# A change to a kernel

A Trainium2 kernel in raw Bass. Each change is traced through the code before it is run; then its result is given, and at the end why.

## The inputs

The reference program's inputs, by name, type and shape:

~~~text
x: float32 [12500, 32]
src: int32 [412500]
dst: int32 [412500]
edge_type_86: int32 [412500]
L0_gnn_attn_w: float32 [64]
L1_gnn_weight: float32 [16, 32, 32]
L1_gnn_w_comp: float32 [86, 16]
L1_gnn_self_loop_weight: float32 [32, 32]
L1_gnn_A1_w: float32 [32, 32]
L1_gnn_A1_b: float32 [32]
L1_gnn_A2_w: float32 [32, 32]
L1_gnn_A2_b: float32 [32]
L1_gnn_rel_emb: float32 [86, 32]
~~~

## The kernel

This version passes the check below. Parts that the changes do not touch are left out, as marked.

~~~python
from contextlib import ExitStack
import concourse.bass as bass
from concourse import mybir
fp32 = mybir.dt.float32
bf16 = mybir.dt.bfloat16
u32 = mybir.dt.uint32
ALU = mybir.AluOpType
ACT = mybir.ActivationFunctionType
AX = mybir.AxisListType
P = 128
N, D, E = 12500, 32, 412500
RELS, BASES = 86, 16
J = 98
NP = P * J
K = 62
GROUPS = 52
T = K * GROUPS
EP = P * T
EB = 512
NEB = EP // EB
SB = 14
SH = SB // 2
# ... lines 23 to 25 left out
KT = T - GROUPS1 * K1
NB = 4
QUADS = GROUPS // NB
F0 = D + 2
W0 = D + 2
R8 = 16
RP = -(-RELS // R8)
SLOTS = RP * R8
# ... lines 34 to 36 left out
STORED = (RP - 1) * W1 + M1 + (RELS - (RP - 1) * R8) * D
CN = 3 * D + SLOTS
CHUNKS = 7
TB = 3
JQ = J // CHUNKS
WC = RELS * D + CN
PB = 512 // D
BIG = 1.0e38
FAR = 4.0e6
SLOPE = 0.01
EPS = 1e-5
assert 2 * (GROUPS - NB + 1) == J and PB == R8 and GROUPS1 % 2 == 0 and 0 < KT < K1
assert E <= EP and T * (P - 1) < E and N <= NP and EP % EB == 0 and J % SB == 0
class Order:
    def __init__(self, engine, sem):
        self.engine, self.sem, self.count = engine, sem, 0
    def done(self, ins):
        ins.then_inc(self.sem, 1)
        self.count += 1
        self.engine.wait_ge(self.sem, self.count)
def build(nc, x, src, dst, etype, attn_w, weight, w_comp, self_w, a1_w, a1_b, a2_w, a2_b, rel_emb, out):
    def dram(name, shape, dt=fp32):
        return nc.dram_tensor(name, shape, dt, kind="Internal").ap()
# ... lines 60 to 65 left out
    feat0_d = dram("layer0_rows", (NP, F0))
# ... lines 67 to 73 left out
    with ExitStack() as ctx:
        def sb(name, shape, dt=fp32):
            return ctx.enter_context(nc.sbuf_tensor(name, shape, dt))
        def sem(name):
            return ctx.enter_context(nc.semaphore(name))
        cont = sb("same_dst_as_before", [P, T])
        xt = sb("x_nodes", [P, J, D])
        h = sb("h_nodes", [P, J, D])
        agg = sb("aggregate_nodes", [P, J, W0])
# ... lines 83 to 96 left out
        ident = sb("identity", [P, P])
# ... lines 98 to 109 left out
        idx = sb("edge_row_index", [P, NB, K], u32)
# ... lines 111 to 113 left out
        cbase_u = sb("chunk_base_u", [P, 1], u32)
        prev, cnt, full, thr, cbase, cedge, y0init, mnew, mcar, e1, e2, cneg = (one[:, i:i + 1] for i in range(12))
        ylast = sb("last_y_hat", [P, D])
        rel_u = sb("slot_u", [P, R8], u32)
        slots = sb("slot", [P, R8])
        rel = sb("relation_of_edge", [P, 2, K1], u32)
        crow = sb("carry_row", [P, 2 * D])
# ... lines 121 to 123 left out
        LOW = 25800
        AW = LOW + T
        arena = sb("arena", [P, AW])
        sdst_e = arena[:, LOW:AW]
        def view(at, shape, dt=None):
            n = 1
            for s in shape:
                n *= s
            assert at + n <= AW
            v = arena[:, at:at + n]
            if dt is not None:
                v = v.bitcast(dt)
                shape = shape[:-1] + [shape[-1] * (2 if dt == bf16 else 1)]
            if len(shape) == 2:
                v = v.rearrange("p (a b) -> p a b", b=shape[1])
            if len(shape) == 3:
                v = v.rearrange("p (a b c) -> p a b c", b=shape[1], c=shape[2])
            return v
        place_at = [0]
        def take(shape, dt=None):
            v = view(place_at[0], shape, dt)
            n = 1
            for size in shape:
                n *= size
            place_at[0] += n
            return v
# ... lines 150 to 155 left out
        sq0 = sdst_e[:, 0:J * D].rearrange("p (j c) -> p j c", c=D)
        rowi = eti
        z0 = view(0, [T])
        place_at[0] = 0
        g0_from_top = view(LOW - NB * K * F0, [NB, K, F0])
        g0 = [g0_from_top[:, NB - 1 - b, :, :] for b in range(NB)]
        feat0 = agg[:, :, :].rearrange("p j c -> p (j c)")[:, 0:J * F0].rearrange("p (j c) -> p j c", c=F0)
        r0 = take([K, W0])
        r0t = take([D + 1, K + 1])
        x0x = take([D + 1, K + 1])
        e0 = take([K])
        el0 = take([K])
        neg0 = take([K])
        tm0 = take([K])
        d0 = take([2 * K])
        ct = take([3 * P])
        cy = take([P])
        cn = take([P])
        cd = take([2 * P])
        cf = take([P])
        tb = view(0, [TB, RP, W1])
        place_at[0] = TB * RP * W1
        hsp = take([J + 1, P], bf16)
        hT = take([TB, P], bf16)
        centered = zeros[:, 0:JQ * D].rearrange("p (j c) -> p j c", c=D)
        squares = zeros[:, JQ * D:2 * JQ * D].rearrange("p (j c) -> p j c", c=D)
        place_at[0] = 0
# ... lines 183 to 195 left out
        ps = ctx.enter_context(nc.psum_tensor("ps", [P, 8, 512], fp32))
        counted = ps[:, 6:8, :].rearrange("p b c -> p (b c)")[:, 0:NEB]
        nidp = ps[:, 7, 512 - J:512]
        by_column = ps[:, 0:7, :].rearrange("p b c -> p (b c)")
        hrow = by_column[:, 0:T].bitcast(u32)
        z0p = by_column[:, 0:T]
        rest = by_column[0:D + 1, 0:WC]
        b0t = ps[:, 0:5, :].rearrange("p b c -> p (b c)")[:, 0:(D + 1) * (K + 1)].rearrange(
            "p (c k) -> p c k", k=K + 1)
        x0b = ps[:, 5, 0:K]
        sdp = ps[:, 6, 0:K]
        neg0p, slope0 = (ps[:, 7, i * K:(i + 1) * K] for i in range(2))
        m0 = ps[:, 7, 2 * K:4 * K + 2].rearrange("p (a k) -> p a k", a=2)
        zp = ps[:, 0:2, :].rearrange("p b c -> p (b c)")[:, 0:D * (K1 + 1)].rearrange("p (c k) -> p c k", k=K1 + 1)
        msp = zp
        zp_tail = ps[:, 0:2, :].rearrange("p b c -> p (b c)")[:, 0:D * (KT + 1)].rearrange(
# ... lines 212 to 221 left out
        s_pool_init = sem("s_pool_init")
# ... lines 223 to 240 left out
        s_sq = sem("s_sq")
# ... lines 242 to 246 left out
        s_feat0 = sem("s_feat0")
        s_feat0_d = sem("s_feat0_d")
# ... lines 249 to 255 left out
        s_idx0 = [sem(f"s_idx0_{i}") for i in range(NB)]
        s_g0 = [sem(f"s_g0_{i}") for i in range(NB)]
        s_g0_free = sem("s_g0_free")
        s_d0 = sem("s_d0")
        s_x0 = sem("s_x0")
        s_sde = sem("s_sde")
        s_sdp = sem("s_sdp")
        s_scan0 = sem("s_scan0")
        s_r0 = sem("s_r0")
        s_r0_d = [sem(f"s_r0_d{i}") for i in range(NB)]
# ... lines 266 to 314 left out
        STEP = 2 * TB
        ready = [0] + list(range(TB + 1, J - 1, STEP)) + [J]
        PARTS = len(ready) - 1
# ... lines 318 to 320 left out
        AHEAD = 2 * JQ
        ZEROED = 16 * (GROUPS + J // 2)
        INDEX, START = 10, 10
# ... lines 324 to 327 left out
        def edges(ap, lo, hi):
            return ap[lo * T:hi * T].rearrange("(p t) -> p t", t=T)
        def nodes(ap, lo, hi):
            return ap[lo * J:hi * J, :].rearrange("(p j) c -> p j c", j=J)
        def flat(ap):
            return ap.rearrange("p c k -> p (c k)")
        def by_edge(ap):
            return ap[:, :, 1:].rearrange("p c k -> p k c")
        def spread(ap, shape):
            return ap.unsqueeze(len(ap.shape)).to_broadcast(shape)
        block = ctx.enter_context(nc.Block())
        @block.sync
        def _(sp):
# ... lines 341 to 348 left out
            def load_edges(tile, ap, landed):
                ap = ap.bitcast(u32)
                for lo, hi in cuts:
                    sp.dma_start(tile[lo:hi, :], edges(ap, lo, hi)).then_inc(landed, 16)
                sp.dma_start(tile[whole:P, 0:e_rest],
                             ap[whole * T:E].rearrange("(p t) -> p t", p=1)).then_inc(landed, 16)
            load_edges(srci, src, s_src_in)
            load_edges(dsti, dst, s_in)
            sp.wait_ge(s_feat0, 1)
            sp.dma_start(feat0_d.rearrange("(p j) c -> p j c", j=J), feat0).then_inc(s_feat0_d, 16)
            load_edges(eti, etype, s_in)
            sp.wait_ge(s_src_in, 4 * 16)
            src_c = src_d.rearrange("(p t) c -> p (t c)", t=T)
            sp.dma_start(src_c, srci).then_inc(s_src_d, 16)
            sp.wait_ge(s_sdst, 1)
            sp.dma_start(sdst_d.rearrange("(p j) c -> p (j c)", j=J), small[:, :]).then_inc(s_sdst_d, 16)
            sp.wait_ge(s_dstf, 1)
            dst_chunks = dst_d.rearrange("(p t) c -> p (t c)", t=T)
            sp.dma_start(dst_chunks, dstf).then_inc(s_dst_d, 16)
            sp.wait_ge(s_dst_d, 16)
            sp.dma_start(prev[1:P, :], dst_chunks[0:P - 1, T - 1:T],
                         allow_slow_non_contiguous=True).then_inc(s_prev, 16)
            sp.dma_start(last_d.rearrange("(k c) -> k c", c=1),
                         dst_d.rearrange("(k e) c -> k (e c)", e=EB)[:, EB - 1:EB],
                         allow_slow_non_contiguous=True).then_inc(s_last_d, 16)
            sp.wait_ge(s_last_d, 16)
            sp.dma_start(samples, last_d.partition_broadcast(P)).then_inc(s_samples, 16)
# ... lines 376 to 398 left out
            sp.dma_start(end_d[1:1 + P].rearrange("(p j) -> p j", j=1), end[:, J - 1:J],
                         allow_slow_non_contiguous=True).then_inc(s_end_d, 16)
            sp.wait_ge(s_end_d, 32)
            sp.dma_start(start[:, 0:1], end_d[0:P].rearrange("(p j) -> p j", j=1),
                         allow_slow_non_contiguous=True).then_inc(s_start, 16)
            row_c = row_d.rearrange("(p t) c -> p (t c)", t=T)
            sp.wait_ge(s_z0_d, 16 * J)
# ... lines 406 to 411 left out
            for to, parts in ((wa, (middle, low, high)), (wb, (low, high, middle))):
                for i, part in enumerate(parts):
                    sp.dma_start(to[(i + 1) * D:(i + 2) * D, :], part[0:D, :]).then_inc(s_wplaced, 16)
            sp.wait_ge(s_src_d, 16)
            z1_h = z1_d.rearrange("(p k t) c -> p k (t c)", p=P, t=K // 2)
            r0_c = r0_d.rearrange("(p t) c -> p t c", t=T)
            def store0(b, g, turn):
                sp.wait_ge(s_r0, g + 1)
                sp.dma_start(r0_c[:, bass.ds(g * K, K), :], r0).then_inc(s_r0_d[b], 16)
                sp.wait_ge(s_r0_d[b], 16 * turn)
                sp.sem_inc(s_r0_free, 1)
                sp.dma_start(z1_h[:, bass.ds(g * 2, 2), :], zeros[:, :].unsqueeze(1).to_broadcast([P, 2, K * D // 2])) \
                    .then_inc(s_zero1_d, 16)
            t_j = table_d.rearrange("(p j r) c -> p j (r c)", j=J, r=RP)
            def clear_unused(g):
                sp.dma_start(t_j[:, bass.ds(g * 2, 2), STORED:RP * W1],
                             zeros[:, 0:RP * W1 - STORED].unsqueeze(1).to_broadcast([P, 2, RP * W1 - STORED])) \
                    .then_inc(s_zero1_d, 16)
            for it in range(0, QUADS - 1):
                for b in range(NB):
                    store0(b, NB * it + b, it + 1)
                    clear_unused(NB * it + b)
                    sp.dma_start(idx[:, b, :], src_c[:, bass.ds((NB * it + b + NB) * K, K)]).then_inc(s_idx0[b], 16)
            for b in range(NB):
                store0(b, GROUPS - NB + b, QUADS)
                if b == 0:
                    clear_unused(GROUPS - NB)
            for b in range(2):
                sp.wait_ge(s_g0[b], 16 * K * QUADS)
                sp.dma_start(idx[:, b, 0:K1], row_c[:, b * K1:(b + 1) * K1]).then_inc(s_idx1[b], 16)
            def store_table(b, n):
                sp.wait_ge(s_ev_act, 6 * n + 12)
                sp.wait_ge(s_ev_dve, 3 * n + 6)
                sp.dma_start(t_j[:, bass.ds(n, 1), 0:STORED].rearrange("p a c -> p (a c)"),
                             tb[:, b, :, :].rearrange("p r c -> p (r c)")[:, 0:STORED]).then_inc(s_tb[b], 16)
# ... lines 447 to 461 left out
            def load1(at, k=K1):
                sp.dma_start(z1[:, 0:k, :], z1_c[:, bass.ds(at, k), :]).then_inc(s_z1, 16)
            def load_rel(b, at, k=K1):
                sp.dma_start(rel[:, b, 0:k], rel_c[:, bass.ds(at, k)]).then_inc(s_rel[b], 16)
            def store1(b, g, turn, k=K1):
                sp.wait_ge(s_r1, g + 1)
                sp.dma_start(r1_c[:, bass.ds(g * K1, k), :], r1[:, 0:k, :]).then_inc(s_r1_d[b], 16)
                sp.wait_ge(s_r1_d[b], 16 * turn)
                sp.sem_inc(s_r1_free, 1)
# ... lines 471 to 506 left out
            sp.wait_ge(s_zero1_d, ZEROED)
            sp.wait_ge(s_feat0_d, 16)
            sp.wait_ge(s_sdst_d, 16)
            sp.wait_ge(s_yhat_d, 16)
            sp.wait_ge(s_cfix_d, 32)
        @block.gpsimd
        def _(pool):
            def gather(tile, table, index, done):
                pool.indirect_dma_start(tile, None, table, bass.IndirectOffsetOnAxis(ap=index, axis=0)) \
                    .then_inc(done, 16)
            pool.iota(nid_u[:, :], [[1, J]], base=0, channel_multiplier=J).then_inc(s_pool_init, 1)
            pool.iota(cbase_u[:, :], [[0, 1]], base=0, channel_multiplier=T).then_inc(s_pool_init, 1)
            pool.iota(rel_u[:, :], [[1, R8]], base=0, channel_multiplier=0).then_inc(s_pool_init, 1)
            pool.memset(ident[:, :], 0.0).then_inc(s_pool_init, 1)
            pool.wait_ge(s_pool_init, 4)
            pool.affine_select(out=ident[:, :], in_=ident[:, :], compare_op=ALU.not_equal, fill=1.0,
                               base=0, pattern=[[-1, P]], channel_multiplier=1).then_inc(s_pool_init, 1)
            pool.wait_ge(s_feat0_d, 16)
            def first0(b, lo=0, hi=K):
                pool.wait_ge(s_idx_first, 1)
                for k in range(lo, hi):
                    gather(g0[b][:, k, :], feat0_d, idx[:, b, k:k + 1], s_g0[b])
# ... lines 529 to 543 left out
            def score_at_start(j):
                pool.indirect_dma_start(z0_d, bass.IndirectOffsetOnAxis(ap=scat[:, j:j + 1], axis=0),
                                        small[:, j:j + 1], None, bounds_check=EP - 1, oob_is_err=False) \
                    .then_inc(s_z0_d, 16)
# ... lines 548 to 554 left out
            for it in range(1, QUADS):
                for b in range(NB):
                    pool.wait_ge(s_idx0[b], 16 * it)
                    pool.wait_ge(s_g0_free, NB * it + b - 1)
                    pool.nop(nofuse=True)
                    for k in range(K):
                        gather(g0[b][:, k, :], feat0_d, idx[:, b, k:k + 1], s_g0[b])
            def fix(rows, width, all_stored, groups, turn):
                pool.wait_ge(all_stored, groups + 1)
                gather(crow[:, 0:width], rows, cedge_u[:, 0:1], s_crow)
                pool.wait_ge(s_cfix, turn)
                pool.indirect_dma_start(rows, bass.IndirectOffsetOnAxis(ap=cedge_u[:, 0:1], axis=0),
                                        cfix[:, 0:width], None).then_inc(s_cfix_d, 16)
                pool.wait_ge(s_cfix_d, 16 * turn)
            fix(r0_d, W0, s_r0_free, GROUPS, 1)
# ... lines 570 to 603 left out
        def _(act):
            for i, at in enumerate(halves):
                act.wait_ge(s_centered, i + 1)
                act.activation(sq0[:, at, :], feat0[:, at, 0:D], ACT.Square).then_inc(s_sq, 1)
            for i, at in enumerate(halves):
                act.wait_ge(s_var, i + 1)
                act.activation(rstd[:, at], small[:, at], ACT.Sqrt).then_inc(s_std, 1)
            act.wait_ge(s_in, 8 * 16)
            act.activation(dstf, dsti, ACT.Copy).then_inc(s_dstf, 1)
            act.wait_ge(s_pool_init, 5)
            act.activation(identb[:, :], ident[:, :], ACT.Copy).then_inc(s_identb, 1)
            act.wait_ge(s_wps, 1)
            per = 5
            for q in range(0, D, per):
                n = min(per, D - q)
                act.activation(wall[0:D, 0:RELS * D].rearrange("i (r o) -> i o r", o=D)[:, q:q + n, :],
                               ps[0:D, q // per, 0:n * RELS].rearrange("i (o r) -> i o r", r=RELS),
                               ACT.Copy).then_inc(s_wrel, 1)
            act.activation(wall[:, RELS * D + 3 * D:RELS * D + 3 * D + RELS], ps[0:D + 1, 6, 2 * RELS:3 * RELS], ACT.Copy).then_inc(s_wrel, 1)
            act.wait_ge(s_wrel, 8)
            act.wait_ge(s_w, 160)
            act.activation(rest, wall[:, :], ACT.Copy).then_inc(s_wrel, 1)
            act.wait_ge(s_wparts, 1)
            act.wait_ge(s_z0, 16)
            act.activation(z0p, z0, ACT.Copy).then_inc(s_z0p, 1)
            act.wait_ge(s_sde, 1)
            act.activation(sdp, sdst_e[:, 0:K], ACT.Copy).then_inc(s_sdp, 1)
            def soft0(g, u, more):
                b = u % 2
                act.wait_ge(s_d0, g + 1)
                act.activation(x0b, d0[:, K:2 * K], ACT.Exp)
                act.activation(x0x[:, :, 1:K + 1], d0[:, 0:K].unsqueeze(1).to_broadcast([P, D + 1, K]), ACT.Exp) \
                    .then_inc(s_x0, 1)
                if more:
                    act.activation(sdp, sdst_e[:, bass.ds((g + 1) * K, K)], ACT.Copy).then_inc(s_sdp, 1)
                act.wait_ge(s_r0_free, g + 1)
                act.activation(r0[:, :, D + 1], m0[:, b, 1:K + 1], ACT.Copy)
                act.wait_ge(s_scan0, g + 1)
                act.activation(r0[:, :, 0:D + 1], by_edge(r0t), ACT.Copy).then_inc(s_r0, 1)
            for it in range(0, QUADS - 1):
                for u in range(NB):
                    soft0(NB * it + u, u, True)
            for u in range(NB):
                soft0(GROUPS - NB + u, u, u < NB - 1)
            act.wait_ge(s_cd, 1)
            act.activation(cd[0:D + 1, :], cd[0:D + 1, :], ACT.Exp).then_inc(s_cx, 1)
            act.wait_ge(s_ce, 1)
            act.activation(one[:, 9:11], one[:, 9:11], ACT.Exp).then_inc(s_cex, 1)
            def root(c):
                at = slice(ready[c], ready[c + 1])
                act.wait_ge(s_sqrt_in, 1 + c)
                act.activation(rstd[:, at], small[:, at], ACT.Sqrt).then_inc(s_sqrt, 1)
            root(0)
            act.sem_inc(s_ev_act, 6)
            def take_transposed(b):
                act.activation(hT[:, b, :], ps[:, 7, 0:2 * P], ACT.Copy).then_inc(s_hT, 1)
            act.wait_ge(s_tp, 1)
            take_transposed(0)
            def slot(n, b):
# ... lines 663 to 666 left out
                for q in (0, 2, 4):
                    act.wait_ge(s_pbank, 6 * n + q + 1)
                    act.activation(tb[:, b, q, M1:W1], ps[:, q, :], ACT.Copy).then_inc(s_ev_act, 1)
                act.wait_ge(s_pnode, n + 2)
                act.activation(tb[:, b, :, X1:M1], ps[:, 6, 0:2 * D].unsqueeze(1).to_broadcast([P, RP, 2 * D]),
                               ACT.Copy).then_inc(s_ev_act, 1)
                act.activation(tb[:, b, :, 0:X1], ps[:, 6, 3 * D:CN].rearrange("p (r a) -> p r a", a=R8),
                               ACT.Copy).then_inc(s_ev_act, 1)
                act.activation(yhat[:, bass.ds(n, 1), :].rearrange("p a c -> p (a c)"), ps[:, 6, 2 * D:3 * D],
                               ACT.Copy).then_inc(s_ev_act, 1)
            for c in range(PARTS):
                if c == 1:
# ... lines 679 to 687 left out
            def relation(b, turn, k=K1):
                act.wait_ge(s_rel[b], 16 * turn)
                act.activation(relp[b][:, 0:k], rel[:, b, 0:k], ACT.Copy)
            def y_starts(g, k=K1, same=contx, y=zp):
                act.activation(same[:, :, 1:], cont[:, bass.ds(g * K1, k)].unsqueeze(1).to_broadcast([P, D, k]),
                               ACT.Copy)
                act.activation(y[:, :, 0], ylast[:, :], ACT.Copy)
                act.wait_ge(s_z1, 16 * (g + 1))
                act.activation(by_edge(y), z1[:, 0:k, :], ACT.Copy).then_inc(s_zp, 1)
            def edges1(g, b, turn, k=K1, scanned=r1t, k_next=K1, same=contx, y=zp):
                act.wait_ge(s_lg, g + 1)
                act.activation(th[:, 0:k], lg[:, 0:k], ACT.Tanh, scale=float(D) ** -0.5).then_inc(s_th, 1)
                act.wait_ge(s_r1_free, g + 1)
                act.activation(r1[:, 0:k, D:2 * D], g1[:, b, 0:k, X1 + D:M1], ACT.Copy).then_inc(s_self, 1)
                if turn is not None:
                    relation(1 - b, turn, k_next)
                act.wait_ge(s_scan1, g + 1)
                if turn is not None:
                    y_starts(g + 1, k_next, same, y)
                act.activation(r1[:, 0:k, 0:D], by_edge(scanned), ACT.Copy).then_inc(s_r1, 1)
            act.wait_ge(s_yl, 1)
            relation(0, 1)
# ... lines 710 to 717 left out
        def _(pe):
            pe.wait_ge(s_w, 160)
            pe.wait_ge(s_kblk, 1)
            bas = basis.rearrange("b (i o) -> b i o", o=D)
            for q in range(D):
                nc.tensor.matmul(ps[0:D, q // 5, q % 5 * RELS:(q % 5 + 1) * RELS], bas[:, :, q], comp_t[:, :],
                                 start=True, stop=True)
            nc.tensor.matmul(ps[0:D + 1, 6, 2 * RELS:3 * RELS], a1b[:, :], rel_t[:, :], start=True, stop=True) \
                .then_inc(s_wps, 1)
            pe.wait_ge(s_pool_init, 5)
            pe.wait_ge(s_wrel, 8)
            pe.wait_ge(s_cin, 1)
            for i in range(3):
                ins = nc.tensor.transpose(ps[0:D + 1, 0, i * P:(i + 1) * P], cin[:, i, :], ident[:, :])
            ins.then_inc(s_ct, 1)
            pe.wait_ge(s_cback, 1)
            nc.tensor.transpose(ps[:, 1, 0:D + 1], cn[0:D + 1, :], ident[0:D + 1, 0:D + 1])
            nc.tensor.transpose(ps[:, 1, D + 1:2 * D + 2], cy[0:D + 1, :], ident[0:D + 1, 0:D + 1]) \
                .then_inc(s_cb, 1)
            pe.wait_ge(s_h1, 1)
            pe.wait_ge(s_identb, 1)
            pe.wait_ge(s_wplaced, 9 * 16)
            def transpose_slot(n):
                parts = hsp[:, bass.ds(n, 1), :].rearrange("p a c -> p (a c)")
                for i in range(2):
                    ins = nc.tensor.matmul(ps[:, 7, i * P:(i + 1) * P], parts[:, i * P:(i + 1) * P], identb[:, :],
                                           start=True, stop=True)
                ins.then_inc(s_tp, 1)
            transpose_slot(0)
            pe.nop(nofuse=True).then_inc(s_pnode, 1)
            def slot(n, b):
                pe.wait_ge(s_hT, n + 1)
                pe.nop(nofuse=True)
                transpose_slot(n + 1)
                for q in range(6):
                    if q % 2 == 0:
                        pe.wait_ge(s_ev_act, 6 * n + q // 2 + 1)
                    else:
                        pe.wait_ge(s_ev_dve, 3 * n + q // 2 + 1)
                    wide = min(PB, RELS - q * PB) * D
                    at = slice(q * 512, q * 512 + wide)
                    nc.tensor.matmul(ps[:, q, 0:wide], hT[:, b, 0:P], wa[:, at], start=True, stop=False)
                    nc.tensor.matmul(ps[:, q, 0:wide], hT[:, b, P:2 * P], wb[:, at], start=False, stop=True) \
                        .then_inc(s_pbank, 1)
                pe.wait_ge(s_ev_act, 6 * n + 6)
                at = slice(RELS * D, WC)
                nc.tensor.matmul(ps[:, 6, 0:CN], hT[:, b, 0:P], wa[:, at], start=True, stop=False)
# ... lines 765 to 767 left out
            for c in range(PARTS):
                pe.wait_ge(s_h1, c + 1)
                count = cols[c + 1] - cols[c]
                for it in range(0, count // TB):
                    for u in range(TB):
                        slot(cols[c] + TB * it + u, u)
                for u in range(count % TB):
                    slot(cols[c] + count // TB * TB + u, u)
            pe.wait_ge(s_cin, 2)
            for i in range(2):
                ins = nc.tensor.transpose(ps[0:D, 0, i * P:(i + 1) * P], cin[:, i, 0:D], ident[:, :])
            ins.then_inc(s_ct, 1)
            pe.wait_ge(s_cback, 2)
            nc.tensor.transpose(ps[:, 1, 0:D], cn1[0:D, :], ident[0:D, 0:D]).then_inc(s_cb, 1)
        @block.vector
        def _(v):
# ... lines 784 to 793 left out
            v.memset(wall[:, RELS * D + 3 * D + RELS:WC], 0.0)
            v.memset(wall[D:D + 1, RELS * D + D:RELS * D + 2 * D], 0.0)
            v.memset(wall[D:D + 1, 0:RELS * D], 0.0).then_inc(s_set, 1)
            v.memset(feat0[:, :, D:D + 1], 1.0)
            v.wait_ge(s_pool_init, 3)
            v.tensor_copy(slots[:, :], rel_u[:, :])
            v.tensor_copy(nid[:, :], nid_u[:, :])
            done(v.tensor_copy(cbase, cbase_u[:, :]))
            roots = [0]
            def layer_norm(at, count, xc, sq, to):
                sm, wide = small[:, at], [P, count, D]
                done(v.tensor_reduce(sm, xt[:, at, :], AX.X, ALU.add))
                done(v.tensor_scalar(sm, sm, -1.0 / D, None, ALU.mult))
                done(v.tensor_tensor(xc, xt[:, at, :], spread(sm, wide), ALU.add))
                done(v.tensor_tensor(sq, xc, xc, ALU.mult))
                done(v.tensor_reduce(sm, sq, AX.X, ALU.add))
                v.tensor_scalar(sm, sm, 1.0 / D, EPS, ALU.mult, ALU.add).then_inc(s_sqrt_in, 1)
                roots[0] += 1
                v.wait_ge(s_sqrt, roots[0])
                done(v.reciprocal(sm, rstd[:, at]))
                return v.scalar_tensor_tensor(out=to, in0=xc, scalar=0.0, in1=spread(sm, wide), op0=ALU.max,
                                              op1=ALU.mult)
            v.wait_ge(s_x, 5 * 16)
            h0 = feat0[:, :, 0:D]
            for at in halves:
                done(v.tensor_reduce(small[:, at], xt[:, at, :], AX.X, ALU.add))
                done(v.tensor_scalar(small[:, at], small[:, at], -1.0 / D, None, ALU.mult))
                v.tensor_tensor(h0[:, at, :], xt[:, at, :], spread(small[:, at], [P, J // 2, D]), ALU.add) \
                    .then_inc(s_centered, 1)
            for i, at in enumerate(halves):
                v.wait_ge(s_sq, i + 1)
                done(v.tensor_reduce(small[:, at], sq0[:, at, :], AX.X, ALU.add))
                v.tensor_scalar(small[:, at], small[:, at], 1.0 / D, EPS, ALU.mult, ALU.add).then_inc(s_var, 1)
# ... lines 827 to 831 left out
            v.wait_ge(s_src_in, 4 * 16)
            v.tensor_copy(idx[:, :, :].rearrange("p b k -> p (b k)"), srci[:, 0:NB * K]).then_inc(s_idx_first, 1)
            def weighted(half):
                w = wattn[:, half * D:(half + 1) * D].unsqueeze(1).to_broadcast([P, J, D])
                done(v.tensor_tensor(sq0, h0, w, ALU.mult))
            weighted(0)
            v.tensor_reduce(feat0[:, :, D + 1], sq0, AX.X, ALU.add).then_inc(s_feat0, 1)
            v.wait_ge(s_feat0, 1)
            weighted(1)
            v.tensor_reduce(small[:, :], sq0, AX.X, ALU.add).then_inc(s_sdst, 1)
            v.wait_ge(s_sdst, 1)
            v.wait_ge(s_in, 8 * 16)
# ... lines 844 to 876 left out
            def starts(at):
                done(v.tensor_tensor(nonempty[:, at], start[:, at], end[:, at], ALU.is_lt))
                done(v.tensor_scalar(kcnt[:, at], nonempty[:, at], -FAR, FAR, ALU.mult, ALU.add))
                v.tensor_tensor(scat[:, at], start[:, at], kcnt[:, at], ALU.add).then_inc(s_nodeidx, 1)
# ... lines 881 to 895 left out
            v.wait_ge(s_nodeidx, 2)
            v.tensor_tensor_scan(sdst_e[:, 0:T], cont[:, :], z0p, y0init, ALU.mult, ALU.add).then_inc(s_sde, 1)
            v.wait_ge(s_sde, 1)
            v.memset(m0[:, 1, K:K + 1], -BIG).then_inc(s_g0_free, 2)
            v.memset(x0x[:, :, 0:1], 0.0)
            v.memset(r0t[:, :, K:K + 1], 0.0).then_inc(s_r0_free, 1)
            v.wait_ge(s_r0_free, 1)
            for it in range(0, QUADS):
                for u in range(NB):
                    g, b = NB * it + u, u % 2
                    at = bass.ds(g * K, K)
                    done(v.tensor_scalar(neg0p, cont[:, at], BIG, -BIG, ALU.mult, ALU.add))
                    v.tensor_copy(neg0, neg0p)
                    v.tensor_copy(b0t[:, :, 0], r0t[:, :, K])
                    v.wait_ge(s_sdp, g + 1)
                    v.wait_ge(s_g0[u], 16 * K * (it + 1))
                    done(v.tensor_tensor(e0, g0[u][:, :, D + 1], sdp, ALU.add))
                    done(v.tensor_scalar(slope0, e0, SLOPE, None, ALU.mult))
                    done(v.tensor_tensor(el0, slope0, e0, ALU.max))
                    v.tensor_copy(m0[:, b, 0:1], m0[:, 1 - b, K:K + 1])
                    done(v.tensor_tensor_scan(m0[:, b, 1:K + 1], neg0p, el0, m0[:, 1 - b, K:K + 1], ALU.add, ALU.max))
                    v.tensor_tensor(d0[:, K:2 * K], el0, m0[:, b, 1:K + 1], ALU.subtract)
                    done(v.tensor_tensor(tm0, m0[:, b, 0:K], neg0, ALU.add))
                    v.tensor_tensor(d0[:, 0:K], tm0, m0[:, b, 1:K + 1], ALU.subtract).then_inc(s_d0, 1)
                    v.wait_ge(s_x0, g + 1)
                    v.tensor_tensor(by_edge(b0t), g0[u][:, :, 0:D + 1], spread(x0b, [P, K, D + 1]), ALU.mult) \
                        .then_inc(s_g0_free, 1)
                    v.wait_ge(s_g0_free, g + 3)
                    v.tensor_tensor_scan(flat(r0t), flat(x0x), flat(b0t), 0.0, ALU.mult, ALU.add).then_inc(s_scan0, 1)
                    v.wait_ge(s_scan0, g + 1)
                    v.wait_ge(s_r0, g + 1)
            F, C = D + 1, P - 1
            v.tensor_copy(cin[:, 0, :], r0t[:, :, K])
            v.tensor_copy(cin[:, 1, :], m0[:, 1, K:K + 1].to_broadcast([P, F]))
            v.tensor_scalar(cin[:, 2, :], thr.to_broadcast([P, F]), BIG, -BIG, ALU.mult, ALU.add).then_inc(s_cin, 1)
            v.tensor_scalar(cneg, cont[:, 0:1], BIG, -BIG, ALU.mult, ALU.add)
            v.memset(cd[0:F, :], 0.0)
# ... lines 933 to 939 left out
            v.tensor_tensor(cd[0:F, 0:C], cf[0:F, 0:C], cy[0:F, 1:P], ALU.subtract)
            v.tensor_tensor(cd[0:F, P:P + C], maxs, cy[0:F, 1:P], ALU.subtract).then_inc(s_cd, 1)
            v.wait_ge(s_cx, 1)
            done(v.tensor_tensor(cf[0:F, 0:C], sums, cd[0:F, P:P + C], ALU.mult))
# ... lines 944 to 950 left out
            v.tensor_tensor(e1, crow[:, F:F + 1], mnew, ALU.subtract)
            v.tensor_tensor(e2, mcar, mnew, ALU.subtract).then_inc(s_ce, 1)
            v.wait_ge(s_cex, 1)
            done(v.tensor_scalar(crow[:, 0:F], crow[:, 0:F], e1, None, ALU.mult))
# ... lines 955 to 970 left out
                def place(first, copies, part):
                    return v.tensor_copy(blocks8[:, :, first:first + copies, :],
                                         part.unsqueeze(2).to_broadcast([P, count, copies, D]))
# ... lines 974 to 982 left out
            def slot(n, b):
                v.wait_ge(s_tb_free, n + 1)
                for q in (1, 3, 5):
                    wide = min(PB, RELS - q * PB) * D
                    v.wait_ge(s_pbank, 6 * n + q + 1)
                    v.tensor_copy(tb[:, b, q, M1:M1 + wide], ps[:, q, 0:wide]).then_inc(s_ev_dve, 1)
# ... lines 989 to 1061 left out
INPUTS = ["x", "src", "dst", "edge_type_86", "L0_gnn_attn_w", "L1_gnn_weight", "L1_gnn_w_comp",
          "L1_gnn_self_loop_weight", "L1_gnn_A1_w", "L1_gnn_A1_b", "L1_gnn_A2_w", "L1_gnn_A2_b", "L1_gnn_rel_emb"]
def kernel(**inputs):
# ... lines 1065 to 1069 left out
    for name in INPUTS:
        a = np.ascontiguousarray(inputs[name])
        arrays[f"in_{name}"] = a
        args.append(nc.dram_tensor(f"in_{name}", a.shape, mybir.dt.from_np(a.dtype), kind="ExternalInput").ap())
    args.append(nc.dram_tensor("out_0", (N, D), fp32, kind="ExternalOutput").ap())
# ... lines 1075 to 1078 left out
~~~

## The check

Each version is built for the chip and then run in the instruction-level simulator with its race detector on. The run must end, and the outputs must be finite and agree with the reference within bounds. A version can fail by a data race, a semaphore race, a deadlock, NaN or inf, wrong values, a read of memory that it has not written, or a refusal by the build. The simulator fills memory that was never written with NaN and refuses most reads of bytes that still belong to an earlier tile.

## Change 1, to the kernel above

~~~diff
--- before.py
+++ after.py
@@ -3,6 +3,7 @@
 from concourse import mybir
 fp32 = mybir.dt.float32
 bf16 = mybir.dt.bfloat16
+fp16 = mybir.dt.float16
 u32 = mybir.dt.uint32
 ALU = mybir.AluOpType
 ACT = mybir.ActivationFunctionType
@@ -44,8 +45,17 @@
 BIG = 1.0e38
 FAR = 4.0e6
 SLOPE = 0.01
+S0, H0 = 0, 1
+PC, BATCH, PARTS0 = 12, 4, 3
+PERG = PC // BATCH
+KP = K - PC
+LOWS, HIGHS, TALL = 8, 13, 2
+FP = D + 1
+COLS0 = (GROUPS - NB) * PC
+TW = HIGHS * FP + 1
 EPS = 1e-5
 assert 2 * (GROUPS - NB + 1) == J and PB == R8 and GROUPS1 % 2 == 0 and 0 < KT < K1
+assert J == LOWS * (HIGHS - 1) + TALL and PC % BATCH == 0 and HIGHS <= R8
 assert E <= EP and T * (P - 1) < E and N <= NP and EP % EB == 0 and J % SB == 0
 class Order:
     def __init__(self, engine, sem):
@@ -114,6 +124,12 @@
         cbase_u = sb("chunk_base_u", [P, 1], u32)
         prev, cnt, full, thr, cbase, cedge, y0init, mnew, mcar, e1, e2, cneg = (one[:, i:i + 1] for i in range(12))
         ylast = sb("last_y_hat", [P, D])
+        code_u = sb("code_u", [P, PC], u32)
+        high_u = sb("high_u", [P, PC], u32)
+        code = sb("code", [P, PC], fp16)
+        identh = sb("identity_h", [P, P], fp16)
+        lowid_u = sb("low_id_u", [P, LOWS], u32)
+        lowid = sb("low_id", [P, LOWS])
         rel_u = sb("slot_u", [P, R8], u32)
         slots = sb("slot", [P, R8])
         rel = sb("relation_of_edge", [P, 2, K1], u32)
@@ -173,6 +189,16 @@
         cn = take([P])
         cd = take([2 * P])
         cf = take([P])
+        onehot = [take([LOWS, BATCH * P // 2], bf16) for _ in range(2)]
+        tparts = [take([LOWS, TW // 2], bf16) for _ in range(2)]
+        assert place_at[0] <= LOW - NB * K * F0
+        spare0 = h[:, :, :].rearrange("p j c -> p (j c)")
+        tparts.append(spare0[:, 0:LOWS * TW // 2].bitcast(bf16).rearrange("p (a b) -> p a b", a=LOWS))
+        spare0 = spare0[:, LOWS * TW // 2:]
+        picked = [spare0[:, i * HIGHS * FP:(i + 1) * HIGHS * FP].rearrange("p (a c) -> p a c", c=FP) for i in range(2)]
+        spare0 = spare0[:, 2 * HIGHS * FP:]
+        high0 = [spare0[:, i * PC * HIGHS:(i + 1) * PC * HIGHS].rearrange("p (k a) -> p k a", a=HIGHS) for i in range(2)]
+        tab = agg[:, :, :].rearrange("p j c -> p (j c)")[:, 0:J * F0].rearrange("p (j c) -> p j c", c=F0)
         tb = view(0, [TB, RP, W1])
         place_at[0] = TB * RP * W1
         hsp = take([J + 1, P], bf16)
@@ -202,10 +228,11 @@
         rest = by_column[0:D + 1, 0:WC]
         b0t = ps[:, 0:5, :].rearrange("p b c -> p (b c)")[:, 0:(D + 1) * (K + 1)].rearrange(
             "p (c k) -> p c k", k=K + 1)
-        x0b = ps[:, 5, 0:K]
-        sdp = ps[:, 6, 0:K]
-        neg0p, slope0 = (ps[:, 7, i * K:(i + 1) * K] for i in range(2))
-        m0 = ps[:, 7, 2 * K:4 * K + 2].rearrange("p (a k) -> p a k", a=2)
+        B4 = (D + 1) * (K + 1) - 4 * 512
+        x0b, sdp, neg0p, slope0 = (ps[:, 4, B4 + i * K:B4 + (i + 1) * K] for i in range(4))
+        m0 = ps[:, 4, B4 + 4 * K:B4 + 6 * K + 2].rearrange("p (a k) -> p a k", a=2)
+        codes = ps[:, 5, 0:BATCH * P]
+        found = [ps[:, 6 + i, 0:HIGHS * FP] for i in range(2)]
         zp = ps[:, 0:2, :].rearrange("p b c -> p (b c)")[:, 0:D * (K1 + 1)].rearrange("p (c k) -> p c k", k=K1 + 1)
         msp = zp
         zp_tail = ps[:, 0:2, :].rearrange("p b c -> p (b c)")[:, 0:D * (KT + 1)].rearrange(
@@ -256,6 +283,13 @@
         s_idx0 = [sem(f"s_idx0_{i}") for i in range(NB)]
         s_g0 = [sem(f"s_g0_{i}") for i in range(NB)]
         s_g0_free = sem("s_g0_free")
+        s_tab = sem("s_tab")
+        s_parts0 = sem("s_parts0")
+        s_code = sem("s_code")
+        s_codes = sem("s_codes")
+        s_onehot = sem("s_onehot")
+        s_found = sem("s_found")
+        s_picked = sem("s_picked")
         s_d0 = sem("s_d0")
         s_x0 = sem("s_x0")
         s_sde = sem("s_sde")
@@ -362,6 +396,8 @@
             sp.dma_start(src_c, srci).then_inc(s_src_d, 16)
             sp.wait_ge(s_sdst, 1)
             sp.dma_start(sdst_d.rearrange("(p j) c -> p (j c)", j=J), small[:, :]).then_inc(s_sdst_d, 16)
+            sp.wait_ge(s_feat0_d, 16)
+            sp.dma_start(tab, feat0_d.rearrange("(a p) c -> p a c", p=P)).then_inc(s_tab, 16)
             sp.wait_ge(s_dstf, 1)
             dst_chunks = dst_d.rearrange("(p t) c -> p (t c)", t=T)
             sp.dma_start(dst_chunks, dstf).then_inc(s_dst_d, 16)
@@ -417,6 +453,8 @@
             r0_c = r0_d.rearrange("(p t) c -> p t c", t=T)
             def store0(b, g, turn):
                 sp.wait_ge(s_r0, g + 1)
+                if g + NB < GROUPS:
+                    sp.dma_start(idx[:, b, :], src_c[:, bass.ds((g + NB) * K, K)]).then_inc(s_idx0[b], 16)
                 sp.dma_start(r0_c[:, bass.ds(g * K, K), :], r0).then_inc(s_r0_d[b], 16)
                 sp.wait_ge(s_r0_d[b], 16 * turn)
                 sp.sem_inc(s_r0_free, 1)
@@ -431,13 +469,12 @@
                 for b in range(NB):
                     store0(b, NB * it + b, it + 1)
                     clear_unused(NB * it + b)
-                    sp.dma_start(idx[:, b, :], src_c[:, bass.ds((NB * it + b + NB) * K, K)]).then_inc(s_idx0[b], 16)
             for b in range(NB):
                 store0(b, GROUPS - NB + b, QUADS)
                 if b == 0:
                     clear_unused(GROUPS - NB)
             for b in range(2):
-                sp.wait_ge(s_g0[b], 16 * K * QUADS)
+                sp.wait_ge(s_g0[b], 16 * (K + KP * (QUADS - 1)))
                 sp.dma_start(idx[:, b, 0:K1], row_c[:, b * K1:(b + 1) * K1]).then_inc(s_idx1[b], 16)
             def store_table(b, n):
                 sp.wait_ge(s_ev_act, 6 * n + 12)
@@ -517,8 +554,9 @@
             pool.iota(nid_u[:, :], [[1, J]], base=0, channel_multiplier=J).then_inc(s_pool_init, 1)
             pool.iota(cbase_u[:, :], [[0, 1]], base=0, channel_multiplier=T).then_inc(s_pool_init, 1)
             pool.iota(rel_u[:, :], [[1, R8]], base=0, channel_multiplier=0).then_inc(s_pool_init, 1)
+            pool.iota(lowid_u[:, :], [[P, LOWS]], base=0, channel_multiplier=1).then_inc(s_pool_init, 1)
             pool.memset(ident[:, :], 0.0).then_inc(s_pool_init, 1)
-            pool.wait_ge(s_pool_init, 4)
+            pool.wait_ge(s_pool_init, 5)
             pool.affine_select(out=ident[:, :], in_=ident[:, :], compare_op=ALU.not_equal, fill=1.0,
                                base=0, pattern=[[-1, P]], channel_multiplier=1).then_inc(s_pool_init, 1)
             pool.wait_ge(s_feat0_d, 16)
@@ -557,7 +595,7 @@
                     pool.wait_ge(s_idx0[b], 16 * it)
                     pool.wait_ge(s_g0_free, NB * it + b - 1)
                     pool.nop(nofuse=True)
-                    for k in range(K):
+                    for k in range(KP):
                         gather(g0[b][:, k, :], feat0_d, idx[:, b, k:k + 1], s_g0[b])
             def fix(rows, width, all_stored, groups, turn):
                 pool.wait_ge(all_stored, groups + 1)
@@ -604,13 +642,13 @@
         def _(act):
             for i, at in enumerate(halves):
                 act.wait_ge(s_centered, i + 1)
-                act.activation(sq0[:, at, :], feat0[:, at, 0:D], ACT.Square).then_inc(s_sq, 1)
+                act.activation(sq0[:, at, :], feat0[:, at, H0:H0 + D], ACT.Square).then_inc(s_sq, 1)
             for i, at in enumerate(halves):
                 act.wait_ge(s_var, i + 1)
                 act.activation(rstd[:, at], small[:, at], ACT.Sqrt).then_inc(s_std, 1)
             act.wait_ge(s_in, 8 * 16)
             act.activation(dstf, dsti, ACT.Copy).then_inc(s_dstf, 1)
-            act.wait_ge(s_pool_init, 5)
+            act.wait_ge(s_pool_init, 6)
             act.activation(identb[:, :], ident[:, :], ACT.Copy).then_inc(s_identb, 1)
             act.wait_ge(s_wps, 1)
             per = 5
@@ -724,8 +762,35 @@
                                  start=True, stop=True)
             nc.tensor.matmul(ps[0:D + 1, 6, 2 * RELS:3 * RELS], a1b[:, :], rel_t[:, :], start=True, stop=True) \
                 .then_inc(s_wps, 1)
-            pe.wait_ge(s_pool_init, 5)
+            pe.wait_ge(s_pool_init, 6)
+            def spell(n):
+                g, q = NB + n // PERG, n % PERG
+                pe.wait_ge(s_code, g - NB + 1)
+                for c in range(BATCH):
+                    at = q * BATCH + c
+                    ins = nc.tensor.matmul(codes[:, c * P:(c + 1) * P], code[:, at:at + 1].to_broadcast([P, P]),
+                                           identh[:, :], start=True, stop=True)
+                ins.then_inc(s_codes, 1)
+            def find(col):
+                n, c = col // BATCH, col % BATCH
+                if col >= 2:
+                    pe.wait_ge(s_picked, col - 1)
+                for a in range(LOWS):
+                    wide = (HIGHS if a < TALL else HIGHS - 1) * FP
+                    for i in range(PARTS0):
+                        ins = nc.tensor.matmul(found[col % 2][:, 0:wide], onehot[n % 2][:, a, c * P:(c + 1) * P],
+                                               tparts[i][:, a, 0:wide], start=a == 0 and i == 0,
+                                               stop=a == LOWS - 1 and i == PARTS0 - 1)
+                ins.then_inc(s_found, 1)
             pe.wait_ge(s_wrel, 8)
+            pe.wait_ge(s_parts0, 1)
+            spell(0)
+            for n in range(COLS0 // BATCH):
+                pe.wait_ge(s_onehot, n + 1)
+                if n + 1 < COLS0 // BATCH:
+                    spell(n + 1)
+                for c in range(BATCH):
+                    find(n * BATCH + c)
             pe.wait_ge(s_cin, 1)
             for i in range(3):
                 ins = nc.tensor.transpose(ps[0:D + 1, 0, i * P:(i + 1) * P], cin[:, i, :], ident[:, :])
@@ -794,10 +859,11 @@
             v.memset(wall[:, RELS * D + 3 * D + RELS:WC], 0.0)
             v.memset(wall[D:D + 1, RELS * D + D:RELS * D + 2 * D], 0.0)
             v.memset(wall[D:D + 1, 0:RELS * D], 0.0).then_inc(s_set, 1)
-            v.memset(feat0[:, :, D:D + 1], 1.0)
-            v.wait_ge(s_pool_init, 3)
+            v.memset(feat0[:, :, H0 + D:H0 + D + 1], 1.0)
+            v.wait_ge(s_pool_init, 4)
             v.tensor_copy(slots[:, :], rel_u[:, :])
             v.tensor_copy(nid[:, :], nid_u[:, :])
+            v.tensor_copy(lowid[:, :], lowid_u[:, :])
             done(v.tensor_copy(cbase, cbase_u[:, :]))
             roots = [0]
             def layer_norm(at, count, xc, sq, to):
@@ -814,7 +880,7 @@
                 return v.scalar_tensor_tensor(out=to, in0=xc, scalar=0.0, in1=spread(sm, wide), op0=ALU.max,
                                               op1=ALU.mult)
             v.wait_ge(s_x, 5 * 16)
-            h0 = feat0[:, :, 0:D]
+            h0 = feat0[:, :, H0:H0 + D]
             for at in halves:
                 done(v.tensor_reduce(small[:, at], xt[:, at, :], AX.X, ALU.add))
                 done(v.tensor_scalar(small[:, at], small[:, at], -1.0 / D, None, ALU.mult))
@@ -835,7 +901,7 @@
                 w = wattn[:, half * D:(half + 1) * D].unsqueeze(1).to_broadcast([P, J, D])
                 done(v.tensor_tensor(sq0, h0, w, ALU.mult))
             weighted(0)
-            v.tensor_reduce(feat0[:, :, D + 1], sq0, AX.X, ALU.add).then_inc(s_feat0, 1)
+            v.tensor_reduce(feat0[:, :, S0], sq0, AX.X, ALU.add).then_inc(s_feat0, 1)
             v.wait_ge(s_feat0, 1)
             weighted(1)
             v.tensor_reduce(small[:, :], sq0, AX.X, ALU.add).then_inc(s_sdst, 1)
@@ -900,30 +966,93 @@
             v.memset(x0x[:, :, 0:1], 0.0)
             v.memset(r0t[:, :, K:K + 1], 0.0).then_inc(s_r0_free, 1)
             v.wait_ge(s_r0_free, 1)
-            for it in range(0, QUADS):
-                for u in range(NB):
-                    g, b = NB * it + u, u % 2
-                    at = bass.ds(g * K, K)
-                    done(v.tensor_scalar(neg0p, cont[:, at], BIG, -BIG, ALU.mult, ALU.add))
-                    v.tensor_copy(neg0, neg0p)
-                    v.tensor_copy(b0t[:, :, 0], r0t[:, :, K])
-                    v.wait_ge(s_sdp, g + 1)
-                    v.wait_ge(s_g0[u], 16 * K * (it + 1))
-                    done(v.tensor_tensor(e0, g0[u][:, :, D + 1], sdp, ALU.add))
-                    done(v.tensor_scalar(slope0, e0, SLOPE, None, ALU.mult))
-                    done(v.tensor_tensor(el0, slope0, e0, ALU.max))
-                    v.tensor_copy(m0[:, b, 0:1], m0[:, 1 - b, K:K + 1])
-                    done(v.tensor_tensor_scan(m0[:, b, 1:K + 1], neg0p, el0, m0[:, 1 - b, K:K + 1], ALU.add, ALU.max))
-                    v.tensor_tensor(d0[:, K:2 * K], el0, m0[:, b, 1:K + 1], ALU.subtract)
-                    done(v.tensor_tensor(tm0, m0[:, b, 0:K], neg0, ALU.add))
-                    v.tensor_tensor(d0[:, 0:K], tm0, m0[:, b, 1:K + 1], ALU.subtract).then_inc(s_d0, 1)
-                    v.wait_ge(s_x0, g + 1)
-                    v.tensor_tensor(by_edge(b0t), g0[u][:, :, 0:D + 1], spread(x0b, [P, K, D + 1]), ALU.mult) \
-                        .then_inc(s_g0_free, 1)
-                    v.wait_ge(s_g0_free, g + 3)
-                    v.tensor_tensor_scan(flat(r0t), flat(x0x), flat(b0t), 0.0, ALU.mult, ALU.add).then_inc(s_scan0, 1)
-                    v.wait_ge(s_scan0, g + 1)
-                    v.wait_ge(s_r0, g + 1)
+            def landed0(g):
+                return 16 * (K + KP * (g // NB))
+            def scores0(g):
+                u, b, at = g % NB, g % 2, bass.ds(g * K, K)
+                done(v.tensor_scalar(neg0p, cont[:, at], BIG, -BIG, ALU.mult, ALU.add))
+                v.tensor_copy(neg0, neg0p)
+                v.tensor_copy(b0t[:, :, 0], r0t[:, :, K])
+                v.wait_ge(s_sdp, g + 1)
+                v.wait_ge(s_g0[u], landed0(g))
+                done(v.tensor_tensor(e0, g0[u][:, :, S0], sdp, ALU.add))
+                done(v.tensor_scalar(slope0, e0, SLOPE, None, ALU.mult))
+                done(v.tensor_tensor(el0, slope0, e0, ALU.max))
+                v.tensor_copy(m0[:, b, 0:1], m0[:, 1 - b, K:K + 1])
+                done(v.tensor_tensor_scan(m0[:, b, 1:K + 1], neg0p, el0, m0[:, 1 - b, K:K + 1], ALU.add, ALU.max))
+                v.tensor_tensor(d0[:, K:2 * K], el0, m0[:, b, 1:K + 1], ALU.subtract)
+                done(v.tensor_tensor(tm0, m0[:, b, 0:K], neg0, ALU.add))
+                v.tensor_tensor(d0[:, 0:K], tm0, m0[:, b, 1:K + 1], ALU.subtract).then_inc(s_d0, 1)
+            def weigh0(g):
+                v.wait_ge(s_x0, g + 1)
+                v.tensor_tensor(by_edge(b0t), g0[g % NB][:, :, H0:H0 + D + 1], spread(x0b, [P, K, D + 1]), ALU.mult) \
+                    .then_inc(s_g0_free, 1)
+                v.wait_ge(s_g0_free, g + 3)
+            def scan0(g):
+                if g > 0:
+                    v.wait_ge(s_r0, g)
+                v.tensor_tensor_scan(flat(r0t), flat(x0x), flat(b0t), 0.0, ALU.mult, ALU.add).then_inc(s_scan0, 1)
+                v.wait_ge(s_scan0, g + 1)
+            def take_codes(g):
+                v.wait_ge(s_idx0[g % NB], 16 * (g // NB))
+                of = idx[:, g % NB, KP:K]
+                done(v.tensor_scalar(code_u[:, :], of, LOWS * P - 1, None, ALU.bitwise_and))
+                v.tensor_copy(code[:, :], code_u[:, :]).then_inc(s_code, 1)
+                done(v.tensor_scalar(high_u[:, :], of, 10, None, ALU.logical_shift_right))
+                done(v.tensor_tensor(high0[g % 2], spread(high_u[:, :], [P, PC, HIGHS]),
+                                     slots[:, 0:HIGHS].unsqueeze(1).to_broadcast([P, PC, HIGHS]), ALU.is_equal))
+            def mark(n, lows):
+                v.wait_ge(s_codes, n + 1)
+                for a in lows:
+                    ins = v.tensor_scalar(onehot[n % 2][:, a, :], codes, lowid[:, a:a + 1], None, ALU.is_equal)
+                if lows[-1] == LOWS - 1:
+                    ins.then_inc(s_onehot, 1)
+            def pick(g, i):
+                col = (g - NB) * PC + i
+                wide = [P, HIGHS, FP]
+                v.wait_ge(s_found, col + 1)
+                v.tensor_tensor(picked[col % 2], found[col % 2].rearrange("p (a c) -> p a c", c=FP),
+                                spread(high0[g % 2][:, i, :], wide), ALU.mult).then_inc(s_picked, 1)
+                v.wait_ge(s_picked, col + 1)
+                done(v.tensor_reduce(g0[g % NB][:, KP + i, 0:FP], picked[col % 2].rearrange("p a c -> p c a"),
+                                     AX.X, ALU.add))
+            scores0(0)
+            weigh0(0)
+            scan0(0)
+            v.wait_ge(s_tab, 16)
+            wide, tall = slice(0, LOWS * (HIGHS - 1)), slice(LOWS * (HIGHS - 1), J)
+            tab_wide = tab[:, wide, 0:FP].rearrange("p (b a) c -> p a b c", a=LOWS)
+            tab_tall = tab[:, tall, 0:FP]
+            for i in range(PARTS0):
+                of = tparts[i][:, :, 0:HIGHS * FP].rearrange("p a (b c) -> p a b c", c=FP)
+                of_wide, of_tall = of[:, :, 0:HIGHS - 1, :], of[:, 0:TALL, HIGHS - 1, :]
+                v.tensor_copy(of_wide, tab_wide)
+                done(v.tensor_copy(of_tall, tab_tall))
+                if i < PARTS0 - 1:
+                    v.tensor_tensor(tab_wide, tab_wide, of_wide, ALU.subtract)
+                    done(v.tensor_tensor(tab_tall, tab_tall, of_tall, ALU.subtract))
+            v.tensor_copy(identh[:, :], ident[:, :]).then_inc(s_parts0, 1)
+            take_codes(NB)
+            mark(0, range(LOWS))
+            per = LOWS // BATCH
+            for g in range(1, GROUPS):
+                to = g + NB - 1
+                more = to < GROUPS
+                scores0(g)
+                for i in range(PC if more else 0):
+                    n, c = (to - NB) * PERG + i // BATCH, i % BATCH
+                    if i == PC - BATCH and to + 1 < GROUPS:
+                        take_codes(to + 1)
+                    if n + 1 < COLS0 // BATCH:
+                        mark(n + 1, range(c * per, (c + 1) * per))
+                    pick(to, i)
+                    if i == 0:
+                        weigh0(g)
+                    if i == 1:
+                        scan0(g)
+                if not more:
+                    weigh0(g)
+                    scan0(g)
             F, C = D + 1, P - 1
             v.tensor_copy(cin[:, 0, :], r0t[:, :, K])
             v.tensor_copy(cin[:, 1, :], m0[:, 1, K:K + 1].to_broadcast([P, F]))
~~~

### Trace

**Step 1. The hunks.**
- Constants: PC=12, BATCH=4, KP=50, FP=33, COLS0=576, TW=430. The score moves to column 0, h to 1..32, ones to 33.
- SBUF: code_u, high_u, code, identh, lowid_u and lowid. Arena: onehot, two tparts. In h: third tparts, picked, high0. In agg: tab.
- PSUM: x0b, sdp, neg0p, slope0 and m0 leave banks 5, 6, 7 for bank 4, behind b0t. codes takes bank 5, found banks 6 and 7.
- Seven semaphores are added.
- Sync: a tab load, an earlier idx reload, a changed s_g0 total.
- Pool: a fourth iota, waits shifted, 50 gathers per later group.
- ACT: H0 slice, wait 6.
- PE: spell and find.
- Vector: layout, then the loop split into scores0, weigh0, scan0, take_codes, mark, pick.

**Step 2. Sizes.** The take calls give r0 2108, r0t 2079, x0x 2079, small tiles 372, carry tiles 1024: 7662 words. onehot adds 4096 and tparts 3440, reaching 15198, below 25800-8432=17368. In h, 1720+858+312=2890 is below 3136. Bank 4: b0t ends at 2079-2048=31; four K slices reach 279; m0 reaches 405, below 512. New tensors take about 440 bytes; the full SBUF total cannot be formed. Other uses of h and the arena are in lines left out.

**Step 3. Is the row selection right?** tab[p,a] holds row 128a+p. `code = idx & 1023` equals 128(a%8)+p, and `idx >> 10` equals a//8. 1023 is exact in fp16. spell gives codes[m,n]=code[n]; lowid[p,a]=128a+p matches it. The wide view puts j at (j%8, j//8), and j=96,97 go to high 12, as `TALL`=2 says. found is 429 columns, inside one bank; the start matmul has a=0, the widest. Three bf16 parts carry about 24 bits. pick writes columns 0..32. The ones at column 33 remain from the first full gather, whose 16*62 count scores0 waits for. Closed.

**Step 4. Is ident complete when identh reads it?** Vector itself waited only for s_pool_init 4. ACT waits 6 before identb, and later increments s_sdp; scores0(0) waits `s_sdp, g + 1`. The chain covers affine_select. Closed. Pool waits 5 after four iotas and the memset, as it should.

**Step 5. Does tab overwrite live feat0?** Sync waits s_sdst, behind weighted(1), then s_feat0_d 16. ACT's Square reads ended before vector's s_sq waits. The tab load is then safe among the printed users.

**Step 6. idx and gather counts.** store0(0,0) waits s_r0 1 and reloads idx for group 4; s_r0 1 follows scan0(0), which follows the landing of group 0. take_codes(4) waits s_idx0[0] 16, after scan0(0). Middle: take_codes(20) runs at g=16, i=8, after scan0(16) at i=1, so the reload is reachable. Its reads precede group 20's own s_r0, which gates the next reload. s_g0 reaches 16(62+50*12) last, as both waiters ask. Pool waits s_g0_free G-1, which is weigh0(G-4): 2+(G-3). Closed.

**Step 7. The PE loop.** mark(0) waits s_codes 1 from spell(0). At n=0 PE waits s_onehot 1, issues spell(1), then find(0), find(1); find(2) waits s_picked 1. Vector at g=1,i=0 runs mark(1) on s_codes 2, then pick col 0. Middle, n=3: spell(3) needs s_code 2, sent at i=8, before mark(3) starts. By i=8 the three spells of the current group were consumed, so code may be rewritten. mark(n+1) reuses the onehot half whose finds were all picked. Last: g=48 picks to=51, col 575; n+1=144 is skipped. No cycle. found alternates banks, and find waits s_picked and pick waits s_found, so PE and DVE stay apart there; codes is rewritten only after s_onehot.

**Step 8. What replaced the loop-end `v.wait_ge(s_r0, g + 1)`?** scan0(g) waits s_r0 g before overwriting r0t. Bytes of m0: scores0(g) writes half g%2, whose ACT read in soft0(g-2) ended before scan0(g-1) passed s_r0 g-1. No byte race. The bank is another question: the removed wait also kept scores0 apart from ACT's m0 read.

**Step 9. Do two engines meet in bank 4?** The Trainium skill's PSUM page says ScalarE and VectorE accesses to one bank and quadrant at once raise PSUM_COLLISION, even for disjoint columns and for two reads, and that no hardware arbitrates.
At the start vector increments s_sde, waits it, and runs `v.memset(m0[:, 1, K:K + 1], -BIG)` in bank 4, then the neg0p write in bank 4. ACT, released by that same s_sde, runs `act.activation(sdp, ...)` in bank 4. Vector's s_sdp wait comes only later, after neg0p and b0t. Nothing orders the pair. Before the change sdp was bank 6 and m0, neg0p bank 7.

**Step 10. Does it recur?** In group 0, ACT sends s_x0 then writes sdp for group 1 in bank 4. Vector, released by s_x0 1, runs weigh0(0), reading x0b and writing b0t's tail, both in bank 4, with no wait between. Next, ACT reads m0[:,0] while scan0(0) reads b0t through bank 4. Then scores0(1) writes neg0p in bank 4 with s_r0 1 not waited. For g=20 the picks may put time between s_x0 and weigh0, but no semaphore does. The last groups, 49 to 51, have no picks and repeat group 0. All 128 partitions are used, so no quadrant separation saves it.

**Step 11. Weighing.** Selection arithmetic, index reuse, handshakes and byte ordering close on printed lines. Bank 4 does not: sdp, x0b, m0 and neg0p are shared by ScalarE and VectorE with nothing ordering their accesses, first at sdp against the m0 memset. The forecast is a PSUM bank conflict. The remaining doubt is whether disjoint columns of one bank are reported between these two engines, and what the omitted lines keep in h and the arena.

Verdict before the run: it fails with a data race (chance of passing: 39 in 100).

### Result

The version failed with a data race.

~~~text
PsumBankConflict: PSUM bank conflict (core 0): DVE WRITE(ps) and the earlier Activation WRITE(ps) both use PSUM bank 4, partitions 0-31, and nothing orders them: the earlier instruction is Activation instruction #17 and engine DVE is only synchronized with Activation instructions through #16.
Prior Instruction I-22049 : ACT Activation wait:S[s_sde]>=1 out=[dt.float32@ps_set+2141:[[4096, 128], [1, 62]]] in=[dt.float32@arena_set+25800:[[29024, 128], [1, 62]], 0, 1, 0] func=ActivationFunctionType.Copy  update:S[s_sdp]++1
Current Instruction I-43770 : DVE Memset out=[dt.float32@ps_set+2452:[[4096, 128], [1, 1]]] mode=Const constant=4271273625  update:S[s_g0_free]+=2
~~~

## Trying a fix

Step 9 found it: Activation #17 writes sdp at ps+2141 and DVE's memset writes m0 at ps+2452, both in bank 4 after s_sde. Step 10 adds x0b and later m0 reads. Moving x0b, sdp and m0 to idle ct leaves bank 4 to DVE; ct's reuse needs s_r0 GROUPS first.

~~~diff
--- before.py
+++ after.py
@@ -230,6 +230,7 @@
             "p (c k) -> p c k", k=K + 1)
         B4 = (D + 1) * (K + 1) - 4 * 512
-        x0b, sdp, neg0p, slope0 = (ps[:, 4, B4 + i * K:B4 + (i + 1) * K] for i in range(4))
-        m0 = ps[:, 4, B4 + 4 * K:B4 + 6 * K + 2].rearrange("p (a k) -> p a k", a=2)
+        neg0p, slope0 = (ps[:, 4, B4 + i * K:B4 + (i + 1) * K] for i in range(2))
+        x0b, sdp = (ct[:, i * K:(i + 1) * K] for i in range(2))
+        m0 = ct[:, 2 * K:4 * K + 2].rearrange("p (a k) -> p a k", a=2)
         codes = ps[:, 5, 0:BATCH * P]
         found = [ps[:, 6 + i, 0:HIGHS * FP] for i in range(2)]
@@ -1054,4 +1055,5 @@
                     weigh0(g)
                     scan0(g)
+            v.wait_ge(s_r0, GROUPS)
             F, C = D + 1, P - 1
             v.tensor_copy(cin[:, 0, :], r0t[:, :, K])
~~~

Only DVE then touches bank 4 during the groups. The three tiles need 250 of ct's 384 words, so SBUF does not grow, and the added wait puts the last ACT read of m0 before ct is refilled. The risk is an earlier user of those arena words in lines left out, or a fault in h, tab or the selection that the conflict hid. The count s_r0 GROUPS is reached, as in the kernel before the change. Chance of passing: 72 in 100.

The patched version passed the check.

The pass confirms that the reported conflict is gone, and the patch cures it: ACT no longer touches bank 4 in the groups. The patched version was not run on a chip. That ct is idle and when it is refilled rest on left-out lines; its printed neighbours in the arena fit. The added `v.wait_ge(s_r0, GROUPS)` gives up the overlap of the carry's first vector work with the last soft0, and no run tested it alone.

## Why change 1 failed

The rule is that of the Trainium skill's PSUM page: two engines must not touch one bank and quadrant at once. It measured collisions even at disjoint columns, with error 1004 and mostly dropped ScalarE or VectorE writes, so a chip can give an error or wrong data when the accesses overlap in time. Before the change separate banks protected sdp from m0: bank 6 for one, bank 7 for the other.

The trace in hindsight. The forecast was right, and step 9 decided it with the exact pair reported. Step 10 has a false item: "scores0(1) writes neg0p in bank 4 with s_r0 1 not waited". Before scores0(1), `take_codes(NB)` waits s_idx0[0] at 16, and sync issues that load only after s_r0 reaches 1, as step 6 had found. The hazard is real only from scores0(49) on, where no `take_codes` comes between the previous group's m0 read and the neg0p write. Step 10 also says groups 49 to 51 "repeat group 0"; soft0(51) has `more` false and writes no sdp. Its conflict of sdp against weigh0(0) holds from the code but was not reported by a run; the patched version keeps sdp in SBUF. The result settles step 11's doubt about disjoint columns. Step 11 is wrong to list neg0p as shared, since only VectorE touches it, and its "nothing ordering their accesses" is too wide: s_sdp, s_d0 and s_x0 order each write of sdp, m0 and x0b before the other engine's read of it. The doubt about h and the arena in left-out lines is eased only by the patched version's simulator pass.

To carry over. When small PSUM tiles are packed into one bank to free others, list every TensorE, ScalarE and VectorE access to that bank. Each two of them on different engines that share a quadrant need an order, for example by one semaphore or a chain of them, even where columns are disjoint.
